# Layout of the softmax row maxima: one head-by-tile transpose per bf16 part, its copy out of PSUM, and the DMA into the query rows

A Trainium2 kernel in raw Bass, reviewed for correctness before it was run.

## The reference

~~~python
import numpy as np
import jax
import jax.numpy as jnp
def _softmax(x, axis=-1):
    return jax.nn.softmax(x, axis=axis)
def _gelu(x):
    return jax.nn.gelu(x, approximate=True)
def _silu(x):
    return jax.nn.silu(x)
def _sigmoid(x):
    return jax.nn.sigmoid(x)
def _layernorm(x, axis=-1, eps=1e-05):
    m = jnp.mean(x, axis=axis, keepdims=True)
    v = jnp.var(x, axis=axis, keepdims=True)
    return (x - m) / jnp.sqrt(v + eps)
def _scatter_add(tgt, idx, src, axis=0):
    return tgt.at[idx].add(src)
def _segment_sum(src, seg, n):
    return jax.ops.segment_sum(src, seg, n)
kernel_name = 'mk_audio_tower_d1_tok_audfeat512_r4_606d0a'
def setup_inputs(seed: int=0):
    np.random.seed(seed)
    _w = jnp.asarray
    def _rec_inputs():
        import jax
        import jax.numpy as jnp
        _rk = jax.random.key(seed)
        x = -3.53888e-05 + 1.00021 * jax.random.normal(jax.random.fold_in(_rk, 1), (16, 750, 23), jnp.float32)
        return x
    x = _rec_inputs()
    def _L0_tok_setup():
        import jax, jax.numpy as jnp
        import numpy as np
        CONTEXT = 5
        DILATION = 1
        BN_EPS = 1e-05
        def _tdnn_forward(x, W, b, gamma, beta):
            B, T, D = x.shape
            L = T - (CONTEXT - 1) * DILATION
            frames = jnp.stack([jax.lax.dynamic_slice_in_dim(x, k * DILATION, L, axis=1) for k in range(CONTEXT)], axis=2)
            patches = frames.reshape(B, L, CONTEXT * D)
            y = jnp.einsum('blf,of->blo', patches, W) + b
            y = jax.nn.relu(y)
            mean = jnp.mean(y, axis=(0, 1))
            var = jnp.var(y, axis=(0, 1))
            y = (y - mean) * jax.lax.rsqrt(var + BN_EPS) * gamma + beta
            return y
        key = jax.random.key(seed)
        k1, k2, k3 = jax.random.split(key, 3)
        B, T, D, O = (64, 1024, 23, 128)
        x = jax.random.normal(k1, (B, T, D), dtype=jnp.float32)
        fan_in = D * CONTEXT
        bound = 1.0 / np.sqrt(fan_in)
        W = jax.random.uniform(k2, (O, fan_in), dtype=jnp.float32, minval=-bound, maxval=bound)
        b = jax.random.uniform(k3, (O,), dtype=jnp.float32, minval=-bound, maxval=bound)
        gamma = jnp.ones((O,), dtype=jnp.float32)
        beta = jnp.zeros((O,), dtype=jnp.float32)
        return {'x': x, 'W': W, 'b': b, 'gamma': gamma, 'beta': beta}
    _L0_tok_all = _L0_tok_setup()
    _L0_tok_in = {k: v for k, v in _L0_tok_all.items() if k in ('W', 'b', 'gamma', 'beta')}
    del _L0_tok_all
    def _L0_attn_setup():
        import jax, jax.numpy as jnp
        import numpy as np
        N_HEAD = 8
        def _split_heads(x, n_head):
            b, s, c = x.shape
            return x.reshape(b, s, n_head, c // n_head).transpose(0, 2, 1, 3)
        key = jax.random.key(seed)
        ks = jax.random.split(key, 5)
        D = 128
        q = jax.random.normal(ks[0], (2, 1024, D), dtype=jnp.float32)
        s = 0.02
        Wq = jax.random.normal(ks[1], (D, D), dtype=jnp.float32) * s
        Wk = jax.random.normal(ks[2], (D, D), dtype=jnp.float32) * s
        Wv = jax.random.normal(ks[3], (D, D), dtype=jnp.float32) * s
        Wo = jax.random.normal(ks[4], (D, D), dtype=jnp.float32) * s
        z = jnp.zeros((D,), dtype=jnp.float32)
        return {'q': q, 'Wq': Wq, 'bq': z, 'Wk': Wk, 'bk': z, 'Wv': Wv, 'bv': z, 'Wo': Wo, 'bo': z}
    _L0_attn_all = _L0_attn_setup()
    _L0_attn_in = {k: v for k, v in _L0_attn_all.items() if k in ('Wq', 'bq', 'Wk', 'bk', 'Wv', 'bv', 'Wo', 'bo')}
    del _L0_attn_all
    def _L0_ffn_setup():
        import jax, jax.numpy as jnp
        import numpy as np
        B, S, D = (8, 1024, 128)
        H = 512
        O = 128
        E = 8
        TOP_K = 1
        key = jax.random.key(seed)
        ks = jax.random.split(key, 8)
        sc = 0.02
        return {'x': jax.random.normal(ks[0], (B, S, D), dtype=jnp.float32), 'Wr': jax.random.normal(ks[1], (D, E), dtype=jnp.float32) * sc, 'br': jnp.zeros((E,), dtype=jnp.float32), 'W1': jax.random.normal(ks[2], (E, D, H), dtype=jnp.float32) * sc, 'b1': jnp.zeros((E, H), dtype=jnp.float32), 'W2': jax.random.normal(ks[3], (E, H, O), dtype=jnp.float32) * sc, 'b2': jnp.zeros((E, O), dtype=jnp.float32)}
    _L0_ffn_all = _L0_ffn_setup()
    _L0_ffn_in = {k: v for k, v in _L0_ffn_all.items() if k in ('Wr', 'br', 'W1', 'b1', 'W2', 'b2')}
    del _L0_ffn_all
    return {'x': x, 'L0_tok_W': _L0_tok_in['W'], 'L0_tok_b': _L0_tok_in['b'], 'L0_tok_gamma': _L0_tok_in['gamma'], 'L0_tok_beta': _L0_tok_in['beta'], 'L0_attn_Wq': _L0_attn_in['Wq'], 'L0_attn_bq': _L0_attn_in['bq'], 'L0_attn_Wk': _L0_attn_in['Wk'], 'L0_attn_bk': _L0_attn_in['bk'], 'L0_attn_Wv': _L0_attn_in['Wv'], 'L0_attn_bv': _L0_attn_in['bv'], 'L0_attn_Wo': _L0_attn_in['Wo'], 'L0_attn_bo': _L0_attn_in['bo'], 'L0_ffn_Wr': _L0_ffn_in['Wr'], 'L0_ffn_br': _L0_ffn_in['br'], 'L0_ffn_W1': _L0_ffn_in['W1'], 'L0_ffn_b1': _L0_ffn_in['b1'], 'L0_ffn_W2': _L0_ffn_in['W2'], 'L0_ffn_b2': _L0_ffn_in['b2']}
def reference(x, L0_tok_W, L0_tok_b, L0_tok_gamma, L0_tok_beta, L0_attn_Wq, L0_attn_bq, L0_attn_Wk, L0_attn_bk, L0_attn_Wv, L0_attn_bv, L0_attn_Wo, L0_attn_bo, L0_ffn_Wr, L0_ffn_br, L0_ffn_W1, L0_ffn_b1, L0_ffn_W2, L0_ffn_b2):
    import jax
    import jax.numpy as jnp
    def _L0_tok_ref(x, W, b, gamma, beta):
        import jax, jax.numpy as jnp
        import numpy as np
        CONTEXT = 5
        DILATION = 1
        BN_EPS = 1e-05
        def _tdnn_forward(x, W, b, gamma, beta):
            B, T, D = x.shape
            L = T - (CONTEXT - 1) * DILATION
            frames = jnp.stack([jax.lax.dynamic_slice_in_dim(x, k * DILATION, L, axis=1) for k in range(CONTEXT)], axis=2)
            patches = frames.reshape(B, L, CONTEXT * D)
            y = jnp.einsum('blf,of->blo', patches, W) + b
            y = jax.nn.relu(y)
            mean = jnp.mean(y, axis=(0, 1))
            var = jnp.var(y, axis=(0, 1))
            y = (y - mean) * jax.lax.rsqrt(var + BN_EPS) * gamma + beta
            return y
        return _tdnn_forward(x, W, b, gamma, beta)
    def _L0_attn_ref(q, Wq, bq, Wk, bk, Wv, bv, Wo, bo):
        import jax, jax.numpy as jnp
        import numpy as np
        N_HEAD = 8
        def _split_heads(x, n_head):
            b, s, c = x.shape
            return x.reshape(b, s, n_head, c // n_head).transpose(0, 2, 1, 3)
        qp = _split_heads(q @ Wq.T + bq, N_HEAD)
        kp = _split_heads(q @ Wk.T + bk, N_HEAD)
        vp = _split_heads(q @ Wv.T + bv, N_HEAD)
        dh = qp.shape[-1]
        scale = 1.0 / jnp.sqrt(jnp.asarray(dh, dtype=qp.dtype))
        scores = jnp.einsum('bhqd,bhkd->bhqk', qp, kp) * scale
        probs = jax.nn.softmax(scores, axis=-1)
        attn = jnp.einsum('bhqk,bhkd->bhqd', probs, vp)
        b, h, s, _ = attn.shape
        merged = attn.transpose(0, 2, 1, 3).reshape(b, s, h * dh)
        return merged @ Wo.T + bo
    def _L0_ffn_ref(x, Wr, br, W1, b1, W2, b2):
        import jax, jax.numpy as jnp
        import numpy as np
        B, S, D = (8, 1024, 128)
        H = 512
        O = 128
        E = 8
        TOP_K = 1
        b, s, d = x.shape
        xf = x.reshape(-1, d)
        router_logits = xf @ Wr + br
        topk_logits, topk_idx = jax.lax.top_k(router_logits, TOP_K)
        topk_gates = jax.nn.softmax(topk_logits, axis=1)
        out = jnp.zeros((xf.shape[0], O), dtype=x.dtype)
        for k in range(TOP_K):
            idx_k = topk_idx[:, k]
            gate_k = topk_gates[:, k:k + 1]
            for e in range(E):
                h = jax.nn.relu(xf @ W1[e] + b1[e])
                oe = h @ W2[e] + b2[e]
                mask = (idx_k == e)[:, None]
                out = out + jnp.where(mask, gate_k * oe, 0.0)
        return out.reshape(b, s, O)
    h = _L0_tok_ref(x, L0_tok_W, L0_tok_b, L0_tok_gamma, L0_tok_beta)
    h = h + _L0_attn_ref(_layernorm(h, axis=-1), L0_attn_Wq, L0_attn_bq, L0_attn_Wk, L0_attn_bk, L0_attn_Wv, L0_attn_bv, L0_attn_Wo, L0_attn_bo)
    h = h + _L0_ffn_ref(_layernorm(h, axis=-1), L0_ffn_Wr, L0_ffn_br, L0_ffn_W1, L0_ffn_b1, L0_ffn_W2, L0_ffn_b2)
    return h
_drawn_inputs = setup_inputs
def setup_inputs(seed=0):
    import zlib
    import numpy as np
    out = dict(_drawn_inputs(seed))
    spreads = {'L0_tok_gamma': (1.0, 0.2),
     'L0_tok_beta': (0.0, 0.1),
     'L0_attn_bq': (0.0, 0.8),
     'L0_attn_bk': (0.0, 0.8),
     'L0_attn_bv': (0.0, 0.342),
     'L0_attn_bo': (0.0, 0.1),
     'L0_ffn_br': (0.0, 0.1),
     'L0_ffn_b1': (0.0, 0.285),
     'L0_ffn_b2': (0.0, 0.1)}
    factors = {'L0_attn_Wq': 8.0, 'L0_attn_Wk': 8.0, 'L0_attn_Wv': 6.776}
    for name, (base, spread) in spreads.items():
        noise = np.random.default_rng([zlib.crc32(name.encode()), seed]).standard_normal(out[name].shape)
        drawn = base * np.exp(spread * noise) if base else spread * noise
        out[name] = jnp.asarray(drawn.astype(out[name].dtype))
    for name, factor in factors.items():
        out[name] = (out[name] * factor).astype(out[name].dtype)
    return out
~~~

## The kernel before

This version passed the check below.

Parts that the change does not touch are left out, as marked.

~~~python
import concourse.bass as bass
from concourse import mybir
from contextlib import ExitStack
def audio_tower(
    nc: bass.Bass,
    x_t: bass.AP,
    tok_w: bass.AP,
    tok_b: bass.AP,
    gamma: bass.AP,
    beta: bass.AP,
    wq: bass.AP,
    bq: bass.AP,
    wk: bass.AP,
    bk: bass.AP,
    wv: bass.AP,
    bv: bass.AP,
    wo: bass.AP,
    bo: bass.AP,
    wr: bass.AP,
    br: bass.AP,
    w1: bass.AP,
    b1: bass.AP,
# ... lines 23 to 25 left out
):
# ... lines 27 to 29 left out
    ALU = mybir.AluOpType
    ACT = mybir.ActivationFunctionType
    AX = mybir.AxisListType
    FEAT, B, T = x_t.shape
    TAPS, D = tok_w.shape
    CONTEXT = TAPS // FEAT
    L = T - CONTEXT + 1
    HALF = L // 2
    H = 8
    DH = D // H
    NT = -(-L // D)
    LP = NT * D
    LAST = L - (NT - 1) * D
    GH = 4
    QUAD = 32
    E, _, HID = w1.shape
    JH = HID // D
    EPS = 1e-5
    SCALE = DH ** -0.5
    NTOK = B * L
    CAP = (-(-NTOK // D) + 1) * D
    DEAD = E * CAP
    SLOTS = (NTOK + E * (D - 1)) // D
    ROUND = 6
    EARLY = ((B - 1) * L - E * (D - 1)) // D // ROUND * ROUND
    assert SLOTS <= 128
    FAR = 1 << 20
    ROW = 2 * D + 4
    ID, GATE = 2 * D, 2 * D + 1
    Q_PARTS = (0, 0, 1, 1, 0, 2)
    K_PARTS = (0, 1, 0, 1, 2, 0)
    KR = len(Q_PARTS) * DH
    KM = KR + 2
    WIDE_Q = 512
    NARROW_Q = L - WIDE_Q
    WIDE_STEPS = NT * GH
    HALF_STEPS = WIDE_STEPS + NT * GH // 2
    STEPS = 2 * HALF_STEPS
    HALF_GROUPS = 2 * NT
    GROUPS = 2 * HALF_GROUPS
    LEAD = 48
    WEIGH_AT = (7, 11, 15, 19, 24, 27, 31, 32, 34, 35, 37, 39)
    OUT_AT = (28, 40)
    LN1_AT = (13, 15, 16, 18, 20, 21)
    LN2_AT = (29, 32, 33, 35, 36, 37)
    GATE_AT, H_AT = 55, (14, 20)
    T_AT, INV_AT, MULT_AT, BACK_AT, REST_AT = (38, 41, 1, 5), (54, 6), (63, 8), (9, 12), (17, 24)
    ROUTE_AT = (42, 43, 44, 45, 46, 48)
    RANK_AT = (57, 58, 60, 68, 71)
    LOAD1_AT = (20, 22, 24, 26, 29, 30, 35, 36, 38, 39, 41, 42)
    LOAD0_AT = (69, 71, 73, 75, 77, 78, 80, 82, 83, 86, 87, 89)
    SCATTER_AT = (0, 2, 4, 6, 9, 11)
    N_ST, N_MX, N_P = 3, 3, 3
    WIDE = 16
    CHUNKS = ((0, 1), (1, 3), (3, 6), (6, 9), (9, 12), (12, B))
    SPAN = B * T - (CONTEXT - 1)
    q_dram = nc.dram_tensor("q_parts_dram", (D, 3, L), bf16).ap()
    k_dram = nc.dram_tensor("k_parts_dram", (D, 3, L), bf16).ap()
    rows_dram = nc.dram_tensor("routed_rows_dram", (DEAD + D, ROW), fp32).ap()
    out_rows = out.rearrange("b t d -> (b t) d")
    ctx = ExitStack()
    with ctx:
        def sb(name, shape, dt=fp32):
            return ctx.enter_context(nc.sbuf_tensor(name, shape, dt))
        def sem(name):
            return ctx.enter_context(nc.semaphore(name))
        seq = sb("seq", [128, B * LP])
        RING, QW = N_P * GH * WIDE_Q, H * LP // 2
        arena = sb("arena", [128, RING + 2 * QW + 2 * LP])
        patches = arena[0:TAPS, 0:SPAN]
        p_ring = arena[:, 0:RING]
        probs = p_ring.rearrange("p (n j t) -> p n j t", n=N_P, j=GH)
        narrow_probs = p_ring.rearrange("p (n t) -> p n t", n=NT)
        q_rows = [arena[0:KM, RING + QW * n:RING + QW * (n + 1)].bitcast(bf16).rearrange("p (h t) -> p h t", h=H)
                  for n in range(2)]
        xn = arena[:, RING + 2 * QW:RING + 2 * QW + LP].rearrange("p (t d) -> p t d", t=NT)
        merged = arena[:, RING + 2 * QW + LP:RING + 2 * QW + 2 * LP]
        k_rows = [sb(f"k_rows{n}", [KM, H, L], bf16) for n in range(2)]
        values = [sb(f"values{n}", [128, NT, H, 32]) for n in range(3)]
        q_full, k_full = sb("q_full", [128, L]), sb("k_full", [128, L])
        q_rest, k_rest = sb("q_rest", [128, L]), sb("k_rest", [128, L])
        q_part, k_part = sb("q_part", [128, 3, L], bf16), sb("k_part", [128, 3, L], bf16)
        h_t = sb("h_t", [128, LP])
        h_cur = sb("h_cur", [128, NT, D])
        xn_t = sb("xn_t", [128, LP])
        o_un = sb("o_un", [128, 2, LP])
        wo_t, bv_all, bo_t = (o_un[:, 0, D * n:D * (n + 1)] for n in range(3))
        merged_t = sb("merged_t", [128, LP])
        rows = sb("rows", [128, NT, ROW])
        half_max = sb("half_max", [128, H // 2 * NT, 4])
        neg_max = sb("neg_max", [128, H * NT])
        max_parts = sb("max_parts", [128, 2, NT, 2, GH], bf16)
        max_rows = [sb(f"max_rows{g}", [2 * GH, L], bf16) for g in range(2)]
        stats = sb("stats", [128, NT, 6])
        mv = sb("mv", [128, NT, 2])
        var_eps = sb("var_eps", [128, NT])
        m_diff, m_both, m_ss, m_half, m_mean, m_var = (sb(f"m_{n}", [128, NT]) for n in ("diff", "both", "ss", "half", "mean", "var"))
        n_diff, n_both, n_ss, n_half, n_mean, n_var = (sb(f"n_{n}", [128, NT]) for n in ("diff", "both", "ss", "half", "mean", "var"))
        rstd = sb("rstd", [128, NT])
        stats2 = sb("stats2", [128, NT, 6])
        mv2 = mv
        var_eps2 = sb("var_eps2", [128, NT])
        rstd2 = sb("rstd2", [128, NT])
        by_tok = sb("by_tok", [128, 2, LP])
        tok_w_sb, mean_w, bo_bc = by_tok[0:TAPS, 0, 0:D], by_tok[:, 0, D:2 * D], by_tok[:, 0, 2 * D:3 * D]
        bn_stats = by_tok[:, 1, 0:2 * B * 6].rearrange("p (n k) -> p n k", k=6)
        r_den = sb("r_den", [128, 2, LP // QUAD])
        logits = sb("logits", [128, NT, E])
        top = sb("top", [128, NT])
        scored = sb("scored", [128, NT, E])
        scored2 = sb("scored2", [128, NT, E])
        best = sb("best", [128, NT])
        picked = sb("picked", [128, NT, E])
        onehot = sb("onehot", [128, NT + 1, E], bf16)
# ... lines 144 to 172 left out
        W_ALL = B1 + JH
        w_sb = seq[:, 0:E * W_ALL].rearrange("p (e n) -> p e n", e=E)
        W_LAST = -(-E * W_ALL // LP)
# ... lines 176 to 198 left out
        N_W = len(slot_w)
        FRONT_BANKS, TAIL_BANKS = (0, 1, 2, 3, 4, 5, 6, 7), (7, 0, 1, 2, 3, 4, 5)
        psum = ctx.enter_context(nc.psum_tensor("psum", [128, 8, 512], fp32))
# ... lines 202 to 268 left out
        FIRST_LOOP = 1
        FILLS = (("HTOK", 0, 5), ("HTOK", 1, 9), ("PROJ", 0, 12), ("PROJ", 1, 21), ("MAX1", 0, 29), ("XNT", 0, 35),
                 ("XNT", 1, 38), ("Q", 0, 40), ("Q", 1, 45), ("K", 0, 48), ("K", 1, 52), ("V", 0, 56),
                 ("RANK", 0, 58), ("MAX0", 0, 64), ("V", 1, 71))
        EMPTY_AT = {("HTOK", 0): 5, ("HTOK", 1): 9, ("MAX1", 0): 29, ("XNT", 0): 35, ("XNT", 1): 38,
                    ("Q", 0): (42, 43), ("Q", 1): (45, 46), ("K", 0): (49, 50), ("K", 1): (53, 54), ("V", 0): 56,
                    ("MAX0", 0): 65, ("V", 1): 71}
        STAGE = {"V": 2, "MAX1": 0, "HTOK": 2, "XNT": 2, "PROJ": -1, "Q": 2, "MAX0": 1, "K": 2, "RANK": -1}
# ... lines 277 to 297 left out
        def bank_free(engine, i, task, part):
            ahead = {FIRST_BODY: len(FRONT_BANKS), LAST_BODY: len(TAIL_BANKS)}.get(i, 1)
            wait(engine, s_free, max(fill(i, task, part) - ahead, fills_before(i)))
        def in_turn(engine, i, task, part):
            if is_body(i, FIRST_BODY) or is_body(i, LAST_BODY):
                wait(engine, s_free, fill(i, task, part) - 1)
        def scores(i, s):
            return i * STEPS + (s + 1)
# ... lines 306 to 323 left out
        ROUTES, RANKS, MERGED = 6, 4, 4
        TABLES, EARLIES = 12, 10
        TURNS = 10
# ... lines 327 to 334 left out
        FIRST_BODY, LAST_BODY = -2, B
# ... lines 336 to 342 left out
        def split(engine, ops, counts, i, name):
            full, rest, part, k = {"Q": (q_full, q_rest, q_part, 0), "K": (k_full, k_rest, k_part, 3)}[name]
            done = (i + 2) * 6 + k
            engine.wait_ge(s_free, fill(i, name, 1))
            ops.tensor_tensor(rest[:, :], full[:, :], part[:, 0, :], ALU.subtract).then_inc(s_split, 1)
            wait_apart(engine, s_split, done + 1, counts)
            ops.tensor_scalar(part[:, 1, :], rest[:, :], 1.0, None, ALU.mult).then_inc(s_split, 1)
# ... lines 350 to 372 left out
        def weighed_before(i, g, wide, kt):
# ... lines 374 to 376 left out
            return first + kt - 2 if kt >= N_P else first - NT + 2 * kt + 2
        def load_patches(engine, c, low, high):
            t0, t1 = CHUNKS[c][0] * T, min(CHUNKS[c][1] * T, SPAN)
            taps = bass.AP(x_t.tensor, x_t.offset + low * B * T + t0, [[B * T, high - low], [1, CONTEXT], [1, t1 - t0]])
            engine.dma_start(patches[CONTEXT * low:CONTEXT * high, t0:t1], taps)\
                  .then_inc((s_frames if low == 0 else s_rest)[c], 16)
        def load_tok_w(engine, low, high):
            engine.dma_start(tok_w_sb[CONTEXT * low:CONTEXT * high, :],
                             tok_w.rearrange("(k f) d -> f k d", f=FEAT)[low:high, :, :]).then_inc(s_tokw, 16)
        nc.disable_value_cache = True
        block = ctx.enter_context(nc.Block())
        @block.sync
        def _(sp):
# ... lines 390 to 398 left out
            for j in range(GH):
                sp.dma_start(wo_wr[QUAD * j:QUAD * (j + 1), 0:D],
                             wo.rearrange("(g j c) d -> j g c d", g=2, j=GH)[j, :, :, :]).then_inc(s_const, 16)
                sp.dma_start(bv_sb[QUAD * j:QUAD * (j + 1), :],
                             bv.rearrange("(g j c) -> j g c", g=2, j=GH)[j, :, :].unsqueeze(2)).then_inc(s_const, 16)
            sp.wait_ge(s_pool_c, 2)
            sp.dma_start(rows_dram[DEAD:DEAD + D, :], pad_row[:, :]).then_inc(s_pad, 16)
            def load_parts(par, g, name, wanted, i, steps):
                dst, src, parts = {"Q": (q_rows, q_dram, Q_PARTS), "K": (k_rows, k_dram, K_PARTS)}[name]
                for n, part in enumerate(parts):
                    if part in wanted:
                        step = next(steps)
                        if 0 <= i + step // STEPS < B:
                            sp.wait_ge(s_st, scores(i, step))
                        sp.dma_start(dst[par][DH * n:DH * (n + 1), GH * g:GH * (g + 1), 0:L],
                                     src[64 * g:64 * (g + 1), part, :].rearrange("(h j) t -> j h t", j=DH))\
                          .then_inc(s_ld[g], 16)
            def store_q(i, parts):
                for part in parts:
                    if part == 0:
                        sp.wait_ge(s_free, fill(i, "Q", 1))
                    else:
                        sp.wait_ge(s_split, (i + 2) * 6 + part + 1)
                    sp.dma_start(q_dram[:, part, :], q_part[:, part, :]).then_inc(s_q_w, 16)
            def store_k(i, part):
                if part == 0:
                    sp.wait_ge(s_free, fill(i, "K", 1))
                else:
                    sp.wait_ge(s_split, (i + 2) * 6 + part + 4)
                sp.dma_start(k_dram[:, part, :], k_part[:, part, :]).then_inc(s_k_w[part], 16)
            def load_first_heads(i, par):
                sp.wait_ge(s_q_w, (i + 2) * 48 + 48)
                steps = iter(LOAD0_AT)
                load_parts(par, 0, "Q", (0, 1, 2), i, steps)
                for part in range(3):
                    if is_body(i, FIRST_BODY) and part > 0:
                        store_k(i, part)
                for part in range(3):
                    sp.wait_ge(s_k_w[part], (i + 2) * 16 + 16)
                    load_parts(par, 0, "K", (part,), i, steps)
            def body(i, par):
                if live(i, 1):
                    wait(sp, s_st, i * STEPS if live(i, -1) else 0)
                    load_parts(1 - par, 1, "Q", (0, 1, 2), i, iter(LOAD1_AT))
                if live(i, 0):
                    sp.wait_ge(s_free, fill(i, "MAX1", 0))
                    for n in range(2):
                        sp.dma_start(q_rows[par][KR + n:KR + n + 1, GH:H, 0:L],
                                     max_rows[1][GH * n:GH * (n + 1), :]).then_inc(s_mrow, 16)
                if live(i, 1):
                    load_parts(1 - par, 1, "K", (0, 1, 2), i, iter(LOAD1_AT[6:]))
                if isinstance(i, int) and i == W_LAST + 2:
                    sp.wait_ge(s_ln2, W_LAST + 1)
                    sp.dma_start(w_sb[:, :, W1:W1 + HID], w1.rearrange("e p n -> p e n")).then_inc(s_w, 16)
                    for e in range(E):
                        sp.dma_start(w_sb[:, e, W2:W2 + HID].rearrange("p (j n) -> p j n", j=JH),
                                     w2[e].rearrange("(j p) n -> p j n", p=128)).then_inc(s_w, 16)
                    sp.dma_start(w_sb[:, :, B2:B2 + D], b2.partition_broadcast(128)).then_inc(s_w, 16)
                    sp.dma_start(w_sb[:, :, B1:B1 + JH], b1).then_inc(s_w, 16)
                if live(i, 2):
                    wait(sp, s_ld[1], (i + 2) * 192)
                    store_q(i, range(3 if is_body(i, FIRST_BODY) else 1))
                    store_k(i, 0)
                if live(i, 1):
                    sp.wait_ge(s_free, fill(i, "MAX0", 0))
                    for n in range(2):
                        sp.dma_start(q_rows[1 - par][KR + n:KR + n + 1, 0:GH, 0:L],
                                     max_rows[0][GH * n:GH * (n + 1), :]).then_inc(s_mrow, 16)
                if live(i, 2):
                    if not is_body(i, FIRST_BODY):
                        store_q(i, (1, 2))
                        store_k(i, 1)
                        store_k(i, 2)
                    if live(i, 0):
                        sp.wait_ge(s_st, scores(i, HALF_STEPS - 1))
                    load_first_heads(i, par)
            run_bodies(sp, body)
            def load_slot(s, n, r):
                if not isinstance(r, int) or r > 0:
                    sp.wait_ge(s_fy, s - (ROUND - 1))
                first = sp.value_load(slot_r_i[0:1, bass.ds(s, 1)], min_val=0, max_val=DEAD)
                sp.dma_start(slot_rows[n][:, :], rows_dram[bass.ds(first, D), :]).then_inc(s_in[n], 16)
            sp.wait_ge(s_pv, B * GROUPS)
            sp.wait_ge(s_early_tab, 1)
            sp.wait_ge(s_scat, (B - 1) * NT * 16)
            for s in range(2 * ROUND):
                load_slot(s, s % ROUND, s // ROUND)
            pad_regions(sp, range(E))
            sp.wait_ge(s_scat, B * NT * 16)
# ... lines 488 to 500 left out
        def _(pool):
            for c in range(len(CHUNKS)):
                load_patches(pool, c, WIDE, FEAT)
            nc.gpsimd.memset(ident[:, :], 0.0)
            nc.gpsimd.memset(identb[:, :], 0.0)
            nc.gpsimd.memset(before[:, :], 1.0)
            nc.gpsimd.memset(valid[:, :, :], 1.0)
# ... lines 508 to 544 left out
            def merge(st, parts, out_var, counter, done):
# ... lines 546 to 557 left out
                pool.wait_ge(counter, done + 4)
            def body(i, par):
                if live(i, -2):
                    scatter(i, i - 2)
                if live(i, 2):
# ... lines 563 to 574 left out
                    if is_body(i, FIRST_BODY):
                        pool.wait_ge(s_cv, 2)
                    pool.wait_ge(s_free, fill(i, "HTOK", 1))
                    nc.gpsimd.tensor_tensor(h_wr[:, b % 4, :, :], h_wr[:, b % 4, :, :],
                                            row_c[:, :].unsqueeze(1).to_broadcast([128, NT, E]), ALU.add)
# ... lines 580 to 630 left out
        def _(act):
# ... lines 632 to 637 left out
                nc.scalar.activation(seq[:, b * LP + half * HALF:b * LP + (half + 1) * HALF],
                                     psum[:, n % 8, 0:HALF], ACT.Relu, bias=tok_b_sb[:, 0:1]).then_inc(s_tok_y, 1)
            act.wait_ge(s_tok_st, 2 * B + 5)
            act.wait_ge(s_vec_c, 1)
            def normed(b, k):
                last = nc.scalar.activation(h_t[:, HALF * k:HALF * (k + 1)], seq[:, bass.ds(b * LP + HALF * k, HALF)],
                                            ACT.Identity, bias=bn_shift[:, 0:1], scale=bn_scale[:, 0:1])
                if k == 1:
                    last.then_inc(s_ht, 1)
            normed(0, 0)
            normed(0, 1)
            def copy_out(i, name, part, dst):
                act.wait_ge(s_misc, fill(i, name, part))
                in_turn(act, i, name, part)
                if name == "HTOK":
                    nc.scalar.copy(h_wr[:, (i + 2) % 4, 3 * part:3 * (part + 1), :].rearrange("p t e -> p (t e)"),
                                   bank(i, name, part)[:, 3 * D:3 * D + 3 * E])
                nc.scalar.copy(dst, bank(i, name, part)[:, 0:3 * D]).then_inc(s_free, 1)
            def max_out(i, b, g, name):
                act.wait_ge(s_misc, fill(i, name, 0))
                wait(act, s_mrow, (b - 1) * 64 + 32 * (g + 1) if not isinstance(b, int) or b > 0 else 0)
                nc.scalar.copy(max_rows[g][:, :], misc_b[0:2 * GH, 0:L]).then_inc(s_free, 1)
            def q_or_k(i, name, half, k):
                full, part, bias, scale = {"Q": (q_full, q_part, bq4, SCALE), "K": (k_full, k_part, bk_sb, 1.0)}[name]
                dst = (full[:, :] if k == 0 else part[:, 0, :])[:, HALF * half:HALF * (half + 1)]
                if k == 0:
                    act.wait_ge(s_misc, fill(i, name, half))
                    in_turn(act, i, name, half)
                    if name == "Q":
                        wait(act, s_q_w, (i + 2) * 48)
                    else:
                        for n in range(3):
                            wait(act, s_k_w[n], (i + 2) * 16)
                last = nc.scalar.activation(dst, bank(i, name, half)[:, 0:HALF], ACT.Identity, bias=bias[:, 0:1], scale=scale)
                if k == 1:
                    last.then_inc(s_free, 1)
            def values_out(i, k):
                act.wait_ge(s_misc, fill(i, "V", k))
                in_turn(act, i, "V", k)
                nc.scalar.copy(values[(i + 2) % 3][:, 3 * k:3 * (k + 1), :, 0:DH],
                               bank(i, "V", k)[:, 0:3 * D].rearrange("p (t h d) -> p t h d", t=3, h=H)).then_inc(s_free, 1)
            def constants():
                act.wait_ge(s_cp, 2)
                nc.scalar.copy(wo_t, st_bank[0][:, 0:D]).then_inc(s_ca, 1)
                act.wait_ge(s_cp, 3)
                nc.scalar.copy(wo_wr[:, D:D + E], st_bank[2][:, 0:E])
                nc.scalar.copy(bo_t, mx_bank[0][:, 0:D]).then_inc(s_ca, 1)
            def body(i, par):
                if is_body(i, FIRST_BODY + 1):
                    constants()
                for s in range(STEPS):
# ... lines 689 to 700 left out
                    for p, at in ((0, OUT_AT[0]), (1, OUT_AT[1]), (2, HALF_STEPS + OUT_AT[0]), (3, OUT_AT[1] - HALF_STEPS)):
                        b, ahead = (i, 0) if p < 3 else (i - 1, -1)
                        if s == at and live(i, ahead):
# ... lines 704 to 706 left out
                            first, n = ((0, WIDE_Q), (WIDE_Q, NARROW_Q))[p % 2]
                            nc.scalar.copy(o_un[:, p // 2, first:first + n], o_bank[:, 0:n]).then_inc(s_o, 1)
                    if s == EMPTY_AT["MAX1", 0] and live(i, 0):
                        max_out(i, i, 1, "MAX1")
# ... lines 711 to 740 left out
            def xt_evac(s, n):
                act.wait_ge(s_fx, s + 1)
                if not isinstance(s, int) or s >= 2:
                    act.wait_ge(s_f1, s - 1)
                nc.scalar.copy(slot_xt[n % 2][:, :], psum[:, n % 2, 0:D]).then_inc(s_fxt, 1)
            def act_turn(s, n, r):
                if not isinstance(s, int) or s + 1 < SLOTS:
# ... lines 748 to 752 left out
        def _(dve):
# ... lines 754 to 780 left out
            for n in range(2):
                nc.vector.memset(q_rows[n][0:KR, :, L:LP], 0.0)
            dve.wait_ge(s_cp, 1)
            nc.vector.tensor_tensor(wr_c[:, :], wr_sb[:, :], psum[:, 0, 0:E], ALU.subtract).then_inc(s_cw, 1)
            nc.vector.tensor_copy(bv_all, bv_sb[:, 0:1].to_broadcast([128, D])).then_inc(s_cw, 1)
            dve.wait_ge(s_bn_pow, 1)
            nc.vector.tensor_tensor(bn_scale[:, :], bn_rstd[:, :], gamma_sb[:, :], ALU.mult).then_inc(s_tok_st, 1)
            dve.wait_ge(s_tok_st, 2 * B + 3)
            nc.vector.tensor_tensor(bn_ms[:, :], bn_mv[:, 0:1], bn_scale[:, :], ALU.mult).then_inc(s_tok_st, 1)
            dve.wait_ge(s_tok_st, 2 * B + 4)
            nc.vector.tensor_tensor(bn_shift[:, :], beta_sb[:, :], bn_ms[:, :], ALU.subtract).then_inc(s_tok_st, 1)
            dve.wait_ge(s_pool_c, 2)
            def layer_stats(k, tiles_of, st, counter):
                op = nc.vector.bn_stats(st[:, k, :], tiles_of[:, k, 0:D])
                if k == NT - 1:
                    op.then_inc(counter, 1)
            def layer_moments(st, mean_var, out_var, counter, done):
                wait_apart(dve, counter, done + 1, s_apart_v)
                for t in range(NT):
                    last = nc.vector.bn_aggr(mean_var[:, t, :], st[:, t, :])
                last.then_inc(counter, 1)
                dve.wait_ge(counter, done + 2)
                nc.vector.tensor_scalar(out_var[:, :], mean_var[:, :, 1], EPS, None, ALU.add).then_inc(counter, 1)
            def maxima(b, g, n):
                k = 3 * g
                n_g = GH * NT
                full = neg_max[:, n_g * g:n_g * (g + 1)].rearrange("p (u t a) -> p t u a", u=2, a=2)
                high, low = (max_parts[:, g, :, part, :].rearrange("p t (u a) -> p t u a", a=2) for part in range(2))
                if n == 0:
                    dve.wait_ge(s_red, b * STEPS + HALF_STEPS * (g + 1))
                    nc.vector.tensor_reduce(neg_max[:, n_g * g:n_g * (g + 1)].rearrange("p (n a) -> p n a", a=2),
                                            half_max[:, n_g // 2 * g:n_g // 2 * (g + 1), :].rearrange("p n (c a) -> p n a c", c=2),
                                            AX.X, ALU.max, negate=True).then_inc(s_max, 1)
                elif n == 1:
                    dve.wait_ge(s_max, b * 6 + (k + 1))
                    nc.vector.tensor_copy(high, full).then_inc(s_max, 1)
                else:
                    dve.wait_ge(s_max, b * 6 + (k + 2))
                    nc.vector.tensor_tensor(low, full, high, ALU.subtract).then_inc(s_max, 1)
            def turn(r, g, k):
                first = LP // 2 * k
                dve.wait_ge(s_o, r * 4 + 2 * g + 1 + k)
                nc.vector.transpose(by_tok[:, g, first:first + LP // 2], o_un[:, g, first:first + LP // 2])\
                  .then_inc(s_turn, 1)
            def inverse(r, g):
                dve.wait_ge(s_turn, r * TURNS + 4 * g + 2)
                nc.vector.reciprocal(r_den[:, g, :], by_tok[:, g, :].rearrange("p (n c) -> p n c", c=QUAD)[:, :, DH])\
                  .then_inc(s_turn, 1)
            def normalise(r, g):
                dve.wait_ge(s_turn, r * TURNS + 4 * g + 3)
                nc.vector.tensor_tensor(
                    merged.rearrange("p (n c) -> p n c", c=QUAD)[:, :, DH * g:DH * (g + 1)],
                    by_tok[:, g, :].rearrange("p (n c) -> p n c", c=QUAD)[:, :, 0:DH],
                    r_den[:, g, :].unsqueeze(2).to_broadcast([128, LP // QUAD, DH]), ALU.mult).then_inc(s_turn, 1)
            def turn_back(r, k):
                dve.wait_ge(s_turn, r * TURNS + 8)
# ... lines 837 to 843 left out
            def residual(i, r, k):
# ... lines 845 to 852 left out
                nc.vector.tensor_tensor(
                    rows[:, 3 * k:3 * (k + 1), 0:D], both[:, :, 0:D],
                    seq[:, bass.ds(r * LP + 3 * D * k, 3 * D)].rearrange("p (t d) -> p t d", t=3), ALU.add)\
                    .then_inc(s_free, 1)
            def per(a):
                return a[:, :].unsqueeze(2).to_broadcast([128, NT, E])
# ... lines 859 to 881 left out
            def ranks(i, r, k):
# ... lines 883 to 889 left out
                elif k == 1:
                    dve.wait_ge(s_rk, r * RANKS + 1)
                    nc.vector.tensor_tensor(next_row[:, :], bank(i, "RANK", 0)[:, NT * E:(NT + 1) * E], next_row[:, :],
                                            ALU.add)\
                      .then_inc(s_free, 1)
                elif k == 2:
                    nc.vector.tensor_tensor(place1[:, :, :], place[:, :, :], picked[:, :, :], ALU.mult)\
# ... lines 897 to 903 left out
            def early_table():
# ... lines 905 to 910 left out
                dve.wait_ge(s_early, 3)
                nc.vector.tensor_copy(full[:, :], full_i[:, :]).then_inc(s_early, 1)
                dve.wait_ge(s_early, 4)
                nc.vector.tensor_tensor_scan(full_cum[:, :], full[:, :], zero_e[:, :], 0.0, ALU.add, ALU.add)
# ... lines 915 to 945 left out
            def weights(e, n):
                nc.vector.tensor_copy(slot_w[n % N_W].unsqueeze(1), w_sb[:, bass.ds(e, 1), :]).then_inc(s_fw, 1)
            def body(i, par):
                if is_body(i, FIRST_BODY + 1):
                    constants()
                if is_body(i, LAST_BODY):
                    early_table()
                for s in range(STEPS):
# ... lines 954 to 981 left out
                    if s in LN1_AT and live(i, 2):
                        if s == LN1_AT[0]:
                            dve.wait_ge(s_free, fill(i, "HTOK", 1))
                            wait(dve, s_ln_p, ln_p_done(i + 2))
                        layer_stats(LN1_AT.index(s), h_cur, stats, s_ln)
# ... lines 987 to 993 left out
                    if s in LN2_AT and live(i, -1):
                        if s == LN2_AT[0]:
                            dve.wait_ge(s_free, fill(i, "PROJ", 1))
                            wait(dve, s_ln2_p, ln2_p_done(i - 1))
                        layer_stats(LN2_AT.index(s), rows, stats2, s_ln2)
# ... lines 999 to 1062 left out
            run_slots(dve, N_W, dve_turn, late_table)
        @block.tensor
        def _(pe):
            pe.wait_ge(s_tokw, 16 * 2)
            for n in range(2 * B):
# ... lines 1068 to 1072 left out
                if n >= 8:
                    pe.wait_ge(s_tok_y, n - 7)
                nc.tensor.matmul(psum[:, n % 8, 0:HALF], tok_w_sb[:, :],
                                 patches[:, b * T + half * HALF:b * T + (half + 1) * HALF],
                                 start=True, stop=True).then_inc(s_tok, 1)
# ... lines 1078 to 1081 left out
            pe.wait_ge(s_cw, 1)
            nc.tensor.matmul(psum[:, 0, 0:E], mean_w[:, :], wr_sb[:, :], start=True, stop=True).then_inc(s_cp, 1)
            pe.wait_ge(s_cw, 3)
            def quad(dst, weights, moving, start=True, stop=True):
                for n in range(0, dst.shape[0], QUAD):
                    m = min(QUAD, dst.shape[0] - n)
                    last = nc.tensor.matmul(dst[n:n + m], weights[:, n:n + m], moving, start=start, stop=stop)
                return last
            def transposes(to, part, src):
                for n in range(3):
                    last = nc.tensor.transpose(to[:, D * n:D * (n + 1)], src(3 * part + n), ident[:, :])
                return last
            def task(i, par, name, part):
                bank_free(pe, i, name, part)
                to = bank(i, name, part)
                if name == "V":
                    for n in range(3):
                        t = 3 * part + n
                        last = quad(to[:, D * n:D * (n + 1)], xn_t[:, D * t:D * (t + 1)], wv_sb[:, :])
                elif name in ("MAX0", "MAX1"):
                    g = int(name[3])
                    pe.wait_ge(s_max, (i + (1 - g)) * 6 + 3 * (g + 1))
                    for t in range(NT):
                        last = nc.tensor.transpose(misc_b[0:2 * GH, D * t:D * (t + 1)],
                                                   max_parts[:, g, t, :, :].rearrange("p a h -> p (a h)"), identb[:, :])
                elif name == "HTOK":
                    pe.wait_ge(s_ht, (i + 2) + 1)
                    last = transposes(to, part, lambda t: h_t[:, D * t:D * (t + 1)])
                    for n in range(3):
                        t = 3 * part + n
                        last = quad(to[:, 3 * D + E * n:3 * D + E * (n + 1)], h_t[:, D * t:D * (t + 1)], wr_c[:, :])
                elif name == "XNT":
                    pe.wait_ge(s_ln_p, ln_p_done(i + 3) - 1)
                    last = transposes(to, part, lambda t: xn[:, t, :])
                elif name == "PROJ":
                    pe.wait_ge(s_turn, (i - 1) * TURNS + 9 + part)
                    for n in range(3):
                        t = 3 * part + n
                        last = quad(to[:, (D + E) * n:(D + E) * (n + 1)], merged_t[:, D * t:D * (t + 1)], wo_wr[:, :])
                elif name in ("Q", "K"):
                    if name == "Q" and part == 0:
                        pe.wait_ge(s_free, fill(i, "XNT", 1))
                    for first, n in ((0, HALF // 2), (HALF // 2, HALF - HALF // 2)):
                        last = quad(to[:, first:first + n], (wq_sb if name == "Q" else wk_sb)[:, :],
                                    xn_t[:, part * HALF + first:part * HALF + first + n])
                else:
# ... lines 1128 to 1134 left out
            def weigh(b, G):
# ... lines 1136 to 1138 left out
                if kt == 0:
                    wait(pe, s_o, b * 4 + G // NT)
                for j in range(GH):
                    if wide:
                        moving = probs[0:kn(kt), kt % N_P, j, :]
                    else:
                        moving = narrow_probs[0:kn(kt), kt, NARROW_Q * j:NARROW_Q * (j + 1)]
                    last = nc.tensor.matmul(o_bank[32 * j:32 * (j + 1), 0:WIDE_Q if wide else NARROW_Q],
                                            values[b % 3][0:kn(kt), kt, GH * g + j, :], moving,
                                            start=kt == 0, stop=kt == NT - 1, skip_group_check=True)
                last.then_inc(s_pv, 1)
            def constants():
                nc.tensor.transpose(st_bank[0][:, 0:D], wo_wr[:, 0:D], ident[:, :])
                nc.tensor.matmul(st_bank[1][:, 0:D], bv_all, wo_wr[:, 0:D], start=True, stop=True).then_inc(s_cp, 1)
                pe.wait_ge(s_ca, 1)
                pe.wait_ge(s_cv, 1)
                nc.tensor.matmul(st_bank[2][:, 0:E], wo_t, wr_c[:, :], start=True, stop=True)
                nc.tensor.transpose(mx_bank[0][:, 0:D], bo_all[:, :], ident[:, :]).then_inc(s_cp, 1)
                pe.wait_ge(s_ca, 2)
                nc.tensor.matmul(mx_bank[1][:, 0:E], bo_t, wr_c[:, :], start=True, stop=True).then_inc(s_cp, 1)
            def body(i, par):
                if is_body(i, FIRST_BODY + 1):
                    pe.wait_ge(s_free, fills_before(i))
                    constants()
                if is_body(i, LAST_BODY):
                    pe.wait_ge(s_exp, B * STEPS)
                    pe.wait_ge(s_red, B * STEPS)
                for s in range(STEPS):
                    if live(i, 0):
                        g, wide, kt, j = step_of(s)
                        h = GH * g + j
                        if s % HALF_STEPS == 0:
                            pe.wait_ge(s_mrow, i * 64 + 32 * (g + 1))
                        wait(pe, s_exp, scores(i, s) - N_ST)
                        if wide:
                            quad(st_bank[s % N_ST][0:kn(kt), 0:WIDE_Q], k_rows[par][0:KM, h, D * kt:D * kt + kn(kt)],
                                 q_rows[par][0:KM, h, 0:WIDE_Q]).then_inc(s_st, 1)
                        else:
                            for n in range(2):
# ... lines 1178 to 1181 left out
                    if 0 <= b < B:
# ... lines 1183 to 1186 left out
                        if n < 2:
                            quad(mx_bank[m % N_MX][:, 0:WIDE_Q], q_rows[b % 2][0:KR, 2 * u + n, D * t:D * (t + 1)],
                                 k_rows[b % 2][0:KR, 2 * u + n, 0:WIDE_Q]).then_inc(s_mx, 1)
                        else:
                            for a in range(2):
# ... lines 1192 to 1200 left out
                    if is_body(i, LAST_BODY) and s == WEIGH_AT[-1] - HALF_STEPS + 1:
                        pe.wait_ge(s_early, EARLIES)
                        nc.tensor.transpose(tab_bank[0:1, 0:D], early_e[:, :], ident[:, :])
                        nc.tensor.transpose(tab_bank[0:1, D:2 * D], early_r[:, :], ident[:, :]).then_inc(s_early_t, 1)
                    for name, part, at in FILLS:
                        if s == at and live(i, STAGE[name]):
                            task(i, par, name, part)
            run_bodies(pe, body)
            pe.wait_ge(s_free, fill(LAST_BODY, "RANK", 0))
            def late_rows(r):
                if r == 1:
                    pe.wait_ge(s_tab, TABLES - 1)
                    nc.tensor.transpose(tab_bank[0:1, 0:D], slot_e[:, :], ident[:, :])
                    nc.tensor.transpose(tab_bank[0:1, D:2 * D], slot_r[:, :], ident[:, :]).then_inc(s_tab_t, 1)
            def x_t_slot(s, n, r):
                pe.wait_ge(s_in[n], r * 16 + 16)
                if not isinstance(s, int) or s >= 2:
                    pe.wait_ge(s_fxt, s - 1)
                nc.tensor.transpose(psum[:, n % 2, 0:D], slot_rows[n][:, D:2 * D], ident[:, :]).then_inc(s_fx, 1)
            def layer1(s, n):
                pe.wait_ge(s_fw, s + 1)
# ... lines 1222 to 1248 left out
def kernel(**inputs):
# ... lines 1250 to 1266 left out
    args = [nc.dram_tensor(n, v.shape, mybir.dt.from_np(v.dtype), kind="ExternalInput").ap()
# ... lines 1268 to 1270 left out
    args.append(nc.dram_tensor("out_dram", shape, mybir.dt.float32, kind="ExternalOutput").ap())
# ... lines 1272 to 1274 left out
~~~

## The change

The negated row maxima, split into a high and a low bf16 part, are stored as part, head, token tile, so that all 24 head-and-tile columns of one part go through a single transpose. Two transposes into two 32-partition quadrants replace six narrow ones, and ScalarE copies two 24 by 128 blocks instead of one 8 by 746 block. The DMA then lays the 24 rows of a part end to end in the matching query row, four heads of 768 tokens each, padding included.

~~~diff
--- before.py
+++ after.py
@@ -117,10 +117,10 @@
         merged_t = sb("merged_t", [128, LP])
         rows = sb("rows", [128, NT, ROW])
         half_max = sb("half_max", [128, H // 2 * NT, 4])
         neg_max = sb("neg_max", [128, H * NT])
-        max_parts = sb("max_parts", [128, 2, NT, 2, GH], bf16)
-        max_rows = [sb(f"max_rows{g}", [2 * GH, L], bf16) for g in range(2)]
+        max_parts = sb("max_parts", [128, 2, 2, GH, NT], bf16)
+        max_rows = [sb(f"max_rows{g}", [QUAD + GH * NT, D], bf16) for g in range(2)]
         stats = sb("stats", [128, NT, 6])
         mv = sb("mv", [128, NT, 2])
         var_eps = sb("var_eps", [128, NT])
         m_diff, m_both, m_ss, m_half, m_mean, m_var = (sb(f"m_{n}", [128, NT]) for n in ("diff", "both", "ss", "half", "mean", "var"))
@@ -442,10 +442,10 @@
                     load_parts(1 - par, 1, "Q", (0, 1, 2), i, iter(LOAD1_AT))
                 if live(i, 0):
                     sp.wait_ge(s_free, fill(i, "MAX1", 0))
                     for n in range(2):
-                        sp.dma_start(q_rows[par][KR + n:KR + n + 1, GH:H, 0:L],
-                                     max_rows[1][GH * n:GH * (n + 1), :]).then_inc(s_mrow, 16)
+                        sp.dma_start(q_rows[par][KR + n:KR + n + 1, GH:H, :],
+                                     max_rows[1][QUAD * n:QUAD * n + GH * NT, :]).then_inc(s_mrow, 16)
                 if live(i, 1):
                     load_parts(1 - par, 1, "K", (0, 1, 2), i, iter(LOAD1_AT[6:]))
                 if isinstance(i, int) and i == W_LAST + 2:
                     sp.wait_ge(s_ln2, W_LAST + 1)
@@ -461,10 +461,10 @@
                     store_k(i, 0)
                 if live(i, 1):
                     sp.wait_ge(s_free, fill(i, "MAX0", 0))
                     for n in range(2):
-                        sp.dma_start(q_rows[1 - par][KR + n:KR + n + 1, 0:GH, 0:L],
-                                     max_rows[0][GH * n:GH * (n + 1), :]).then_inc(s_mrow, 16)
+                        sp.dma_start(q_rows[1 - par][KR + n:KR + n + 1, 0:GH, :],
+                                     max_rows[0][QUAD * n:QUAD * n + GH * NT, :]).then_inc(s_mrow, 16)
                 if live(i, 2):
                     if not is_body(i, FIRST_BODY):
                         store_q(i, (1, 2))
                         store_k(i, 1)
@@ -655,9 +655,11 @@
                 nc.scalar.copy(dst, bank(i, name, part)[:, 0:3 * D]).then_inc(s_free, 1)
             def max_out(i, b, g, name):
                 act.wait_ge(s_misc, fill(i, name, 0))
                 wait(act, s_mrow, (b - 1) * 64 + 32 * (g + 1) if not isinstance(b, int) or b > 0 else 0)
-                nc.scalar.copy(max_rows[g][:, :], misc_b[0:2 * GH, 0:L]).then_inc(s_free, 1)
+                for n in range(2):
+                    last = nc.scalar.copy(max_rows[g][QUAD * n:QUAD * n + GH * NT, :], misc_b[QUAD * n:QUAD * n + GH * NT, 0:D])
+                last.then_inc(s_free, 1)
             def q_or_k(i, name, half, k):
                 full, part, bias, scale = {"Q": (q_full, q_part, bq4, SCALE), "K": (k_full, k_part, bk_sb, 1.0)}[name]
                 dst = (full[:, :] if k == 0 else part[:, 0, :])[:, HALF * half:HALF * (half + 1)]
                 if k == 0:
@@ -803,10 +805,10 @@
                 nc.vector.tensor_scalar(out_var[:, :], mean_var[:, :, 1], EPS, None, ALU.add).then_inc(counter, 1)
             def maxima(b, g, n):
                 k = 3 * g
                 n_g = GH * NT
-                full = neg_max[:, n_g * g:n_g * (g + 1)].rearrange("p (u t a) -> p t u a", u=2, a=2)
-                high, low = (max_parts[:, g, :, part, :].rearrange("p t (u a) -> p t u a", a=2) for part in range(2))
+                full = neg_max[:, n_g * g:n_g * (g + 1)].rearrange("p (u t a) -> p u a t", u=2, a=2)
+                high, low = (max_parts[:, g, part, :, :].rearrange("p (u a) t -> p u a t", a=2) for part in range(2))
                 if n == 0:
                     dve.wait_ge(s_red, b * STEPS + HALF_STEPS * (g + 1))
                     nc.vector.tensor_reduce(neg_max[:, n_g * g:n_g * (g + 1)].rearrange("p (n a) -> p n a", a=2),
                                             half_max[:, n_g // 2 * g:n_g // 2 * (g + 1), :].rearrange("p n (c a) -> p n a c", c=2),
@@ -1100,11 +1102,11 @@
                         last = quad(to[:, D * n:D * (n + 1)], xn_t[:, D * t:D * (t + 1)], wv_sb[:, :])
                 elif name in ("MAX0", "MAX1"):
                     g = int(name[3])
                     pe.wait_ge(s_max, (i + (1 - g)) * 6 + 3 * (g + 1))
-                    for t in range(NT):
-                        last = nc.tensor.transpose(misc_b[0:2 * GH, D * t:D * (t + 1)],
-                                                   max_parts[:, g, t, :, :].rearrange("p a h -> p (a h)"), identb[:, :])
+                    for n in range(2):
+                        last = nc.tensor.transpose(misc_b[QUAD * n:QUAD * n + GH * NT, 0:D],
+                                                   max_parts[:, g, n, :, :].rearrange("p h t -> p (h t)"), identb[:, :])
                 elif name == "HTOK":
                     pe.wait_ge(s_ht, (i + 2) + 1)
                     last = transposes(to, part, lambda t: h_t[:, D * t:D * (t + 1)])
                     for n in range(3):
~~~

## The check

The check is the build for the chip, then a run in the instruction-level simulator with its race detector on. The run must end, and the outputs must be finite and agree with the reference within bounds. The ways it can end:

A. it passes
B. a data race: two accesses to the same memory (SBUF, PSUM or DRAM) that nothing orders, a PSUM bank conflict among them
C. a semaphore race: a wait that different increments can meet, or an increment or clear that is not ordered with a wait and can change what the wait sees
D. deadlock or hang: instructions wait on each other for ever, whether the build finds the cycle, the simulator stops, or the run times out
E. NaN or inf turns up in an output or on the way
F. wrong values: finite, but they differ from the reference by more than the check allows
G. a read of memory that was never written or still holds another tile's data, or an access out of bounds
H. the build refuses the kernel: no space, an operand or instruction that the hardware rules do not allow, or a check of the builder such as low-precision accumulation
I. the chip stops the program with an error

## The review, before the run

The sizes are L = 746, NT = 6, LP = 768, D = 128, GH = 4, QUAD = 32, KR = 96 and KM = 98.

**Index order.** `neg_max` is laid out as (u t a), with head = 2u + a. The new view `"p (u t a) -> p u a t"` has steps 12, 1, 2 and shape 2, 2, 6. `high` and `low` split the head axis as (u a), so head h and tile t land at column 6h + t. The transpose puts that column on partition 6h + t of its quadrant, with token d along the row. The DMA reads (6h + t, d) in order and writes 768h + 128t + d. All three steps agree. Before and after, `full` needs three free dimensions, so the DVE operands become no deeper.

**DMA shapes: the least trusted place.** The destination is [1, 4, 768] and the source is [24, 128], each 3072 elements. The kernel that passed already copies between unlike shapes. `load_tok_w` fills [80, 128] from [16, 5, 128], and the old maxima DMA filled [1, 4, 746] from [4, 746]. The new destination is contiguous, because `q_rows` has exactly 768 columns per head and the slice now takes all of them. It can therefore be regrouped as 24 runs of 128. If the builder splits the 24 source partitions into 4 by 6 instead, a later dimension steps partitions. The Trainium skill, "DMA: Bandwidth & Descriptors", warns that such an SBUF pattern mis-addresses on silicon. The SBUF destination in `load_tok_w` would meet the same split, and it passed this check.

**Padding columns.** Columns 746 to 767 of rows 96 and 97 are now written. Their source is tile 5, partitions 106 to 127. Those maxima come from query columns cleared by `memset(q_rows[n][0:KR, :, L:LP], 0.0)`, and `load_parts` writes only `0:L`, so they are finite. The visible wide scores read `0:WIDE_Q`. The narrow ones cover `NARROW_Q = L - WIDE_Q`, which ends at L. The maxima matmuls read only `0:KR`. The memset covers rows 0 to 95 and cannot collide with the DMA. The last head ends at the `q_rows` boundary, short of `xn`.

**Arena reuse.** `patches` shares these bytes. The DMA starts after `s_free` for MAX0 or MAX1, which follows the tokenizer matmuls. The added columns belong to the same DMA and inherit its order.

**PSUM.** The outputs are `misc_b[0:24, 0:128]` and `misc_b[32:56, 0:128]`. Both are bf16 in and out, start on quadrant boundaries, and fit inside the bank. Nothing accumulates. ScalarE reads exactly the written partitions and never 24 to 31. `bank_free` still holds the next fill until `s_free`, which the second copy increments.

**Completion.** One increment after two in-order ScalarE copies matches the HTOK path, where the `h_wr` copy precedes the counted copy and Pool relies on `s_free`. On PE the last of the two transposes ends the task, and matmuls finish in order.

**`max_rows` reuse.** ScalarE waits for `(b - 1) * 64 + 32 * (g + 1)` on `s_mrow`. Each sequence still adds 2 × 16 for group 0 and then 2 × 16 for group 1, so the old DMA has read its source. PE's wait of `i * 64 + 32 * (g + 1)` is unchanged.

**`max_parts`.** Each g still owns 48 contiguous elements per partition. PE waits for `3 * (g + 1)` within the sequence's six increments. The `s_max` increments and waits are unchanged.

**Space and partitions.** `max_rows` shrinks from 1492 to 256 bytes per partition. ScalarE starts at partitions 0 and 32 with 24 partitions, which stays within one quadrant.

**Numerics.** The bf16 split and the two added contraction rows are the same values as before. Part n still goes to row KR + n.

Chances: A 86%, B 2%, C 1%, D 1%, E 1%, F 3%, G 2%, H 4%, I 0%.

Forecast: A

## The result

The version passed the check.

## An earlier try

An earlier version of this change produced NaN or inf:

~~~text
NonfiniteError: psum has 1 nan elements, 0.013950892857142856%
~~~

From that version to this one:

~~~diff
--- before.py
+++ after.py
@@ -650,19 +650,21 @@
                 act.wait_ge(s_misc, fill(i, name, part))
                 in_turn(act, i, name, part)
                 if name == "HTOK":
                     nc.scalar.copy(h_wr[:, (i + 2) % 4, 3 * part:3 * (part + 1), :].rearrange("p t e -> p (t e)"),
                                    bank(i, name, part)[:, 3 * D:3 * D + 3 * E])
                 nc.scalar.copy(dst, bank(i, name, part)[:, 0:3 * D]).then_inc(s_free, 1)
             def max_out(i, b, g, name):
                 act.wait_ge(s_misc, fill(i, name, 0))
                 wait(act, s_mrow, (b - 1) * 64 + 32 * (g + 1) if not isinstance(b, int) or b > 0 else 0)
-                nc.scalar.copy(max_rows[g][:, :], misc_b[0:QUAD + GH * NT, 0:D]).then_inc(s_free, 1)
+                for n in range(2):
+                    last = nc.scalar.copy(max_rows[g][QUAD * n:QUAD * n + GH * NT, :], misc_b[QUAD * n:QUAD * n + GH * NT, 0:D])
+                last.then_inc(s_free, 1)
             def q_or_k(i, name, half, k):
                 full, part, bias, scale = {"Q": (q_full, q_part, bq4, SCALE), "K": (k_full, k_part, bk_sb, 1.0)}[name]
                 dst = (full[:, :] if k == 0 else part[:, 0, :])[:, HALF * half:HALF * (half + 1)]
                 if k == 0:
                     act.wait_ge(s_misc, fill(i, name, half))
                     in_turn(act, i, name, half)
                     if name == "Q":
                         wait(act, s_q_w, (i + 2) * 48)
                     else:
~~~

## Which parts matter

Each of these was run through the same check:

- the change without its part at lines 446 to 447 (from `sp.dma_start(q_rows[par][KR + n:KR + n + 1, GH:H, 0:L],`) of the kernel before: was refused by the build ("AssertionError: in_.size() = 512, out.size() = 2984 in_.shape = (4, 128), out.shape = (1, 4, 746) /   line 388, in audio_tower: @block.sync /   line 475, in _: run_bodies(sp, body)")
- the change without its part at lines 465 to 466 (from `sp.dma_start(q_rows[1 - par][KR + n:KR + n + 1, 0:GH, 0:L],`) of the kernel before: was refused by the build ("AssertionError: in_.size() = 512, out.size() = 2984 in_.shape = (4, 128), out.shape = (1, 4, 746) /   line 388, in audio_tower: @block.sync /   line 475, in _: run_bodies(sp, body)")
- the change without its part at lines 659 to 659 (from `nc.scalar.copy(max_rows[g][:, :], misc_b[0:2 * GH, 0:L]).then_inc(s_fr`) of the kernel before: was refused by the build ("AssertionError: tensor_copy partition size mismatch: AP[0] has 56 partitions, AP[1] has 8 partitions /   line 730, in _: run_bodies(act, body) /   line 310, in run_bodies: body(i, i % 2)")

## Why

**The copy out of PSUM is the place that runs decide.** Each part's transpose fills 24 partitions, since `GH * NT` is 4 × 6. Part 0 fills partitions 0 to 23 and part 1 fills 32 to 55. Nothing in this task writes 24 to 31.

The earlier try copied `misc_b[0:QUAD + GH * NT, 0:D]`, which is 56 partitions by 128 columns, or 7168 elements. The tool reported `psum has 1 nan elements, 0.013950892857142856%`, and 1/7168 is exactly that share. So the failing read was this copy. The shown difference between that version and this one is the split into two 24-partition copies, and the split version passed.

The eight partitions of the gap hold 1024 of those elements, yet only one was NaN. The likely reading is that earlier fp32 fills of the same bank left bytes there, and that one 16-bit piece of them decodes as a bf16 NaN. The definition of `misc_b` is left out, so this is inference.

The gap never reached the query rows. The DMA takes `max_rows[1][QUAD * n:QUAD * n + GH * NT, :]`, which skips rows 24 to 31. The check stopped at the read itself.

**Why the gap exists.** The Trainium skill, "TensorE: Matmul & The Clock Gate", places outputs at start partitions 0, 32, 64 or 96. A separate transpose for part 1 that starts at partition 24 would avoid the gap and break that rule (not run).

**Completion count.** `last.then_inc(s_free, 1)` stands outside the loop, so a fill of MAX0 or MAX1 still counts once. Inside the loop it would put `s_free` one ahead per fill. Waits such as the one in `bank_free` could then pass before the bank is empty (not run).

**Shape agreement.** With either old DMA kept, the build refuses: the old slice of the new `max_rows` is `(4, 128)`, 512 elements, against `(1, 4, 746)`, 2984 elements. With the old copy kept, the build reports 56 partitions against 8. The new DMA has 24 × 128 = 3072 elements on one side and 4 × 768 = 3072 on the other. These refusals show that the parts belong together. They do not show what a slip of matching size would do.

**Index order.** `"p (u t a) -> p u a t"` puts head 2u + a, tile t at column 6h + t. The transpose makes that the partition, and the DMA writes it to 768h + 128t. Keeping the old axis order in `full` alone would pair a view of shape 6, 2, 2 with one of shape 2, 2, 6; if the builder let that through, maxima would go to other heads and tiles (not run).

The pass is weak evidence here. The two rows from `KR` on appear to shift every score of one head and query alike. Softmax cancels such a shift unless the exponential overflows or underflows. The index arithmetic carries this point more than the run does.

**Padding.** Writing `:` in place of `0:L` also fills columns 746 to 767. They stay finite because `nc.vector.memset(q_rows[n][0:KR, :, L:LP], 0.0)` clears the queries behind those maxima. The narrow score lines are partly left out; the pass shows no race or non-finite value from them.

**Reuse of `max_rows`.** The waits and increments on `s_mrow` and `s_max` are unchanged.

## On a chip

The DMA's source walks 24 partitions while its destination is declared as `[1, 4, 768]`; the Trainium skill, "DMA: Bandwidth & Descriptors", says an SBUF pattern whose later dimension steps partitions mis-addresses on silicon. How the builder lowers this pair of shapes is not shown. No chip run is shown.

## The review in hindsight

The forecast of A was right. The step that decided it was "ScalarE reads exactly the written partitions and never 24 to 31", which is the very line that separates this version from the try that produced a NaN.

The review did not rank that step high. It named the DMA shapes as "the least trusted place" and gave E 1%, which the pass bears out for this version. The gap between the two quadrants is where this change had in fact failed once, so that place deserved more words: what the gap holds, and that a single wide copy would be stopped by the check although no later reader uses those rows.

There is one real gap in its reasoning. The section on index order traces the mapping correctly, but it does not say that softmax could hide slips there. The maxima appear to act as a shift per head and query, so a passing comparison would support that part weakly.

## What to carry to other kernels

When outputs are moved to separate 32-partition quadrants, look at the partitions left between them. A copy that spans the gap reads bytes that this task did not write, and the check can stop on them even if no later reader uses the result. Copy only the written blocks, and check that the bank's fill count still rises once per fill, and not before every copy has finished.
